# Reordering of the neighbour-count store, fold and degree matmuls in the tail of a two-layer graph-attention kernel

A Trainium2 kernel in raw Bass, reviewed for correctness before it was run.

## The reference

~~~python
import numpy as np
import jax
import jax.numpy as jnp
def _softmax(x, axis=-1):
    return jax.nn.softmax(x, axis=axis)
def _gelu(x):
    return jax.nn.gelu(x, approximate=True)
def _silu(x):
    return jax.nn.silu(x)
def _sigmoid(x):
    return jax.nn.sigmoid(x)
def _layernorm(x, axis=-1, eps=1e-05):
    m = jnp.mean(x, axis=axis, keepdims=True)
    v = jnp.var(x, axis=axis, keepdims=True)
    return (x - m) / jnp.sqrt(v + eps)
def _scatter_add(tgt, idx, src, axis=0):
    return tgt.at[idx].add(src)
def _segment_sum(src, seg, n):
    return jax.ops.segment_sum(src, seg, n)
kernel_name = 'mk_adj_seq_d2_adj_r2_df67eb'
def setup_inputs(seed: int=0):
    np.random.seed(seed)
    _w = jnp.asarray
    def _rec_inputs():
        import jax
        import jax.numpy as jnp
        _gk = jax.random.key(seed)
        x = -0.000929 + 1 * jax.random.normal(jax.random.fold_in(_gk, 1), (4096, 128), jnp.float32)
        _w = (1.0 + jnp.arange(4096, dtype=jnp.float32)) ** (-0.5)
        _w = _w / _w.mean()
        _pij = jnp.clip(0.00390625 * _w[:, None] * _w[None, :], 0.0, 1.0)
        _a = jax.random.uniform(jax.random.fold_in(_gk, 2), (4096, 4096)) < _pij
        _a = jnp.logical_or(_a, jnp.eye(4096, dtype=bool))
        adj = _a.astype(jnp.int32)
        return (x, adj)
    x, adj = _rec_inputs()
    def _L0_gnn_setup():
        import jax, jax.numpy as jnp
        import numpy as np
        DIM = 128
        HEADS = 8
        DIM_FF = 512
        N = 2048
        HEAD_DIM = DIM // HEADS
        SCALE = HEAD_DIM ** (-0.5)
        def layer_norm(x, gamma, beta, eps=1e-05):
            mu = jnp.mean(x, axis=-1, keepdims=True)
            var = jnp.var(x, axis=-1, keepdims=True)
            return (x - mu) * jax.lax.rsqrt(var + eps) * gamma + beta
        key = jax.random.key(seed)
        ks = jax.random.split(key, 8)
        x = jax.random.normal(ks[0], (N, DIM), dtype=jnp.float32)
        adj = jax.random.randint(ks[1], (N, N), 0, 2, dtype=jnp.int32)
        adj = adj.at[jnp.arange(N), jnp.arange(N)].set(1)
        s = 1.0 / np.sqrt(DIM)
        w_qkv = jax.random.normal(ks[2], (DIM, 3 * DIM), dtype=jnp.float32) * s
        w_proj = jax.random.normal(ks[3], (DIM, DIM), dtype=jnp.float32) * s
        b_proj = jnp.zeros((DIM,), jnp.float32)
        w1 = jax.random.normal(ks[4], (DIM, DIM_FF), dtype=jnp.float32) * s
        b1 = jnp.zeros((DIM_FF,), jnp.float32)
        w2 = jax.random.normal(ks[5], (DIM_FF, DIM), dtype=jnp.float32) / np.sqrt(DIM_FF)
        b2 = jnp.zeros((DIM,), jnp.float32)
        g1 = jnp.ones((DIM,), jnp.float32)
        be1 = jnp.zeros((DIM,), jnp.float32)
        g2 = jnp.ones((DIM,), jnp.float32)
        be2 = jnp.zeros((DIM,), jnp.float32)
        return {'x': x, 'adj': adj, 'w_qkv': w_qkv, 'w_proj': w_proj, 'b_proj': b_proj, 'w1': w1, 'b1': b1, 'w2': w2, 'b2': b2, 'g1': g1, 'be1': be1, 'g2': g2, 'be2': be2}
    _L0_gnn_all = _L0_gnn_setup()
    _L0_gnn_in = {k: v for k, v in _L0_gnn_all.items() if k in ('w_qkv', 'w_proj', 'b_proj', 'w1', 'b1', 'w2', 'b2', 'g1', 'be1', 'g2', 'be2')}
    del _L0_gnn_all
    def _L1_gnn_setup():
        import jax, jax.numpy as jnp
        import numpy as np
        N = 4096
        F = 128
        H = 64
        NEG = -9000000000000000.0
        EPS = 1e-05
        key = jax.random.key(seed)
        ks = jax.random.split(key, 6)
        x = jax.random.normal(ks[0], (N, F), jnp.float32)
        adj = jax.random.randint(ks[1], (N, N), 0, 2, jnp.int32)
        Wt = jax.random.normal(ks[2], (H, F), jnp.float32) * (1.0 / np.sqrt(F))
        bt = jnp.zeros((H,), jnp.float32)
        Wa = jax.random.normal(ks[3], (1, H), jnp.float32) * (1.0 / np.sqrt(H))
        ba = jnp.zeros((1,), jnp.float32)
        Wp = jax.random.normal(ks[4], (F, H), jnp.float32) * (1.0 / np.sqrt(H))
        bp = jnp.zeros((F,), jnp.float32)
        gamma = jnp.ones((F,), jnp.float32)
        beta = jnp.zeros((F,), jnp.float32)
        return dict(x=x, adj=adj, Wt=Wt, bt=bt, Wa=Wa, ba=ba, Wp=Wp, bp=bp, gamma=gamma, beta=beta)
    _L1_gnn_all = _L1_gnn_setup()
    _L1_gnn_in = {k: v for k, v in _L1_gnn_all.items() if k in ('Wt', 'bt', 'Wa', 'ba', 'Wp', 'bp', 'gamma', 'beta')}
    del _L1_gnn_all
    return {'x': x, 'adj': adj, 'L0_gnn_w_qkv': _L0_gnn_in['w_qkv'], 'L0_gnn_w_proj': _L0_gnn_in['w_proj'], 'L0_gnn_b_proj': _L0_gnn_in['b_proj'], 'L0_gnn_w1': _L0_gnn_in['w1'], 'L0_gnn_b1': _L0_gnn_in['b1'], 'L0_gnn_w2': _L0_gnn_in['w2'], 'L0_gnn_b2': _L0_gnn_in['b2'], 'L0_gnn_g1': _L0_gnn_in['g1'], 'L0_gnn_be1': _L0_gnn_in['be1'], 'L0_gnn_g2': _L0_gnn_in['g2'], 'L0_gnn_be2': _L0_gnn_in['be2'], 'L1_gnn_Wt': _L1_gnn_in['Wt'], 'L1_gnn_bt': _L1_gnn_in['bt'], 'L1_gnn_Wa': _L1_gnn_in['Wa'], 'L1_gnn_ba': _L1_gnn_in['ba'], 'L1_gnn_Wp': _L1_gnn_in['Wp'], 'L1_gnn_bp': _L1_gnn_in['bp'], 'L1_gnn_gamma': _L1_gnn_in['gamma'], 'L1_gnn_beta': _L1_gnn_in['beta']}
def reference(x, adj, L0_gnn_w_qkv, L0_gnn_w_proj, L0_gnn_b_proj, L0_gnn_w1, L0_gnn_b1, L0_gnn_w2, L0_gnn_b2, L0_gnn_g1, L0_gnn_be1, L0_gnn_g2, L0_gnn_be2, L1_gnn_Wt, L1_gnn_bt, L1_gnn_Wa, L1_gnn_ba, L1_gnn_Wp, L1_gnn_bp, L1_gnn_gamma, L1_gnn_beta):
    import jax
    import jax.numpy as jnp
    def _L0_gnn_ref(x, adj, w_qkv, w_proj, b_proj, w1, b1, w2, b2, g1, be1, g2, be2):
        import jax, jax.numpy as jnp
        import numpy as np
        DIM = 128
        HEADS = 8
        DIM_FF = 512
        N = 2048
        HEAD_DIM = DIM // HEADS
        SCALE = HEAD_DIM ** (-0.5)
        def layer_norm(x, gamma, beta, eps=1e-05):
            mu = jnp.mean(x, axis=-1, keepdims=True)
            var = jnp.var(x, axis=-1, keepdims=True)
            return (x - mu) * jax.lax.rsqrt(var + eps) * gamma + beta
        n = x.shape[0]
        qkv = layer_norm(x, g1, be1) @ w_qkv
        qkv = qkv.reshape(n, 3, HEADS, HEAD_DIM)
        q, k, v = (qkv[:, 0], qkv[:, 1], qkv[:, 2])
        scores = jnp.einsum('nhd,mhd->hnm', q, k) * SCALE
        mask = (adj != 0)[None, :, :]
        scores = jnp.where(mask, scores, -jnp.inf)
        attn = jax.nn.softmax(scores, axis=-1)
        out = jnp.einsum('hnm,mhd->nhd', attn, v).reshape(n, DIM)
        x = x + out @ w_proj + b_proj
        h2 = layer_norm(x, g2, be2)
        ff = jax.nn.gelu(h2 @ w1 + b1) @ w2 + b2
        return x + ff
    def _L1_gnn_ref(x, adj, Wt, bt, Wa, ba, Wp, bp, gamma, beta):
        import jax, jax.numpy as jnp
        import numpy as np
        N = 4096
        F = 128
        H = 64
        NEG = -9000000000000000.0
        EPS = 1e-05
        h = x @ Wt.T + bt
        s = jax.nn.leaky_relu(h @ Wa.T + ba, negative_slope=0.2)
        scores = jnp.where(adj > 0, s, jnp.float32(NEG))
        w = jax.nn.softmax(scores, axis=1)
        neighbor = w @ h
        tf = neighbor @ Wp.T + bp
        y = x + tf
        mu = jnp.mean(y, axis=-1, keepdims=True)
        var = jnp.var(y, axis=-1, keepdims=True)
        return gamma * (y - mu) * jax.lax.rsqrt(var + EPS) + beta
    x = _L0_gnn_ref(x, adj, L0_gnn_w_qkv, L0_gnn_w_proj, L0_gnn_b_proj, L0_gnn_w1, L0_gnn_b1, L0_gnn_w2, L0_gnn_b2, L0_gnn_g1, L0_gnn_be1, L0_gnn_g2, L0_gnn_be2)
    x = _L1_gnn_ref(x, adj, L1_gnn_Wt, L1_gnn_bt, L1_gnn_Wa, L1_gnn_ba, L1_gnn_Wp, L1_gnn_bp, L1_gnn_gamma, L1_gnn_beta)
    return x
_drawn_inputs = setup_inputs
def setup_inputs(seed=0):
    import zlib
    import numpy as np
    out = dict(_drawn_inputs(seed))
    spreads = {'L0_gnn_b_proj': (0.0, 0.1),
     'L0_gnn_b1': (0.0, 0.1),
     'L0_gnn_b2': (0.0, 0.1),
     'L0_gnn_g1': (1.0, 0.2),
     'L0_gnn_be1': (0.0, 0.1),
     'L0_gnn_g2': (1.0, 0.2),
     'L0_gnn_be2': (0.0, 0.1),
     'L1_gnn_bt': (0.0, 0.1),
     'L1_gnn_bp': (0.0, 0.1),
     'L1_gnn_gamma': (1.0, 0.2),
     'L1_gnn_beta': (0.0, 0.1)}
    factors = {}
    for name, (base, spread) in spreads.items():
        noise = np.random.default_rng([zlib.crc32(name.encode()), seed]).standard_normal(out[name].shape)
        drawn = base * np.exp(spread * noise) if base else spread * noise
        out[name] = jnp.asarray(drawn.astype(out[name].dtype))
    for name, factor in factors.items():
        out[name] = (out[name] * factor).astype(out[name].dtype)
    return out
~~~

## The kernel before

This version passed the check below.

Parts that the change does not touch are left out, as marked.

~~~python
from contextlib import ExitStack
import concourse.bass as bass
from concourse import mybir
F32 = mybir.dt.float32
BF16 = mybir.dt.bfloat16
I32 = mybir.dt.int32
ALU = mybir.AluOpType
ACT = mybir.ActivationFunctionType
AX = mybir.AxisListType
ds = bass.ds
P = 128
D = 128
H, HD = 8, 16
HG = H // 2
CH = 512
SUB = CH // P
VW = HD + 1
RT = 32
FF = 512
HID = 64
UNIT = 2.0 ** 40
BIG = 2.0 ** 60
NEG = -9000000000000000.0
SAFE = 66.0
EPS = 1e-5
SLOTS = 6
LEAD = 4
MRING = 8
MGROUP = 4
MAHEAD = 4
PREP = 2 * CH // P
def gnn_kernel(nc, x, adj, adj_t, wq_rows, wk_rows, wv, w_proj, b_proj, w1, b1, w2, b2, g1, be1, g2, be2,
               Wt, wt_t, bt, Wa, ba, wp2, bp, gamma, beta, out):
    N = x.shape[0]
    NT, NC = N // P, N // CH
    TLS = 2 * NC * NT
    TILES = NC * NT
    GROUPS = TILES // MGROUP
    SCALE = float(HD) ** -0.5
    m_dram = nc.dram_tensor("mask_t", (NC, P, NT, CH), BF16).ap()
    a_dram = nc.dram_tensor("attn_t", (NC, P, 2, CH), F32).ap()
    inv_dram = nc.dram_tensor("inverse_t", (NC, H, CH), F32).ap()
    d_dram = nc.dram_tensor("counts_t", (NC, P, MGROUP, CH), BF16).ap()
    shift_dram = nc.dram_tensor("shift_t", (3 * H, N), BF16).ap()
    with ExitStack() as ctx:
        def sb(name, shape, dt):
            return ctx.enter_context(nc.sbuf_tensor(name, shape, dt))
        def sem(name):
            return ctx.enter_context(nc.semaphore(name))
# ... lines 50 to 70 left out
        ps = ctx.enter_context(nc.psum_tensor("ps", [P, 8, CH], F32))
# ... lines 72 to 173 left out
        den, aw, ew = wb(SUB), wb(SUB), wb(SUB)
        counts_sb = [wb(MGROUP * CH // 2).bitcast(BF16).rearrange("p (t q) -> p t q", q=CH) for _ in range(2)]
        BANK_A, BANK_B = (0, 3), (1, 4)
        NM = FF // P
        HALF = NT // 2
        ERING = 5
        B_FF, B_OUT, B_ACC, B_TURN, B_HID, B_PROJ = 0, 2, 3, 5, 6, 7
        counted, counts_stored = sem("counted"), sem("counts_stored")
        counts_in = [sem("counts_in0"), sem("counts_in1")]
        tail_in = sem("tail_in")
        acc_in = [sem("acc_in0"), sem("acc_in1")]
# ... lines 185 to 202 left out
        b_copied, s_made = sem("b_copied"), sem("s_made")
        folded, low_summed, deg_done = sem("folded"), sem("low_summed"), sem("deg_done")
        y_done = sem("y_done")
        den_step, x2c_made, y_step, scaled = sem("den_step"), sem("x2c_made"), sem("y_step"), sem("scaled")
        yr_added, yr_made = sem("yr_added"), sem("yr_made")
        out_made, out_stored = sem("out_made"), [sem("out_stored0"), sem("out_stored1")]
        turns = [0, 2, 1] + list(range(3, 2 * NC))
        def per_row(v, n=D):
            return v.rearrange("p (a d) -> p a d", a=1).to_broadcast([P, SUB, n])
        def by_tile(b, n=D):
            return ps[:, b, 0:SUB * n].rearrange("p (s d) -> p s d", s=SUB)
        def y_bank(s):
            b, at = (B_OUT, s * D) if s < 2 else (B_HID, P + (s - 2) * D)
            return ps[:, b, at:at + D]
        def proj_bank(c):
            return B_PROJ if c > 0 else B_FF + 1
        LOADED = 16 * 4
        def load_sums(sp, c):
            if c >= 2:
                sp.wait_ge(attT_made, c - 1)
                sp.wait_ge(xb_made, c - 1)
            for g in range(2):
                rows_of = a_dram[c, :, g, :].rearrange("(h r) n -> h r n", r=RT)
                sp.dma_start(outs[c % 2][g * HG * HD:(g + 1) * HG * HD, 0, :], rows_of[:, 0:HD, :])\
                    .then_inc(acc_in[c % 2], 16)
            sp.dma_start(outs[c % 2][:, 1, :], inv_dram[c].rearrange("h (a n) -> h a n", a=1).to_broadcast([H, HD, CH]))\
                .then_inc(acc_in[c % 2], 16)
            sp.dma_start(xr[c % 2][:, :, :], x[c * CH:(c + 1) * CH, :].rearrange("(s p) d -> p s d", p=P))\
                .then_inc(acc_in[c % 2], 16)
        def load_head_sums(sp, c):
            sp.wait_ge(acc_stored, 32 * (c + 1))
            if c > 0:
                sp.wait_ge(inverse_stored, 16 * c)
            for g in range(2):
                rows_of = a_dram[c % NC, :, g, :].rearrange("(h r) (s n) -> h r s n", r=RT, s=HD)
                for hh in range(HG):
                    at = (g * HG + hh) * HD
                    sp.dma_start(head_sums[at:at + HD, :], rows_of[hh, HD, :, :]).then_inc(sums_in, 16)
        def store_inverse(sp, c):
            sp.wait_ge(inverted, c + 1)
            sp.dma_start(inv_dram[c % NC].rearrange("h (s n) -> (h s) n", s=HD), head_sums[:, :])\
                .then_inc(inverse_stored, 16)
        def invert(dve, c):
            dve.wait_ge(sums_in, 16 * H * (c + 1))
            nc.vector.reciprocal(head_sums[:, :], head_sums[:, :]).then_inc(inverted, 1)
        def load_edges(sp, i):
            if i >= ERING:
                sp.wait_ge(edges_used, i - ERING + 1)
            j, half = turns[i] // 2, turns[i] % 2
            sp.dma_start(edges[:, i % ERING, :, :], m_dram[j, :, half * HALF:(half + 1) * HALF, :])\
                .then_inc(edges_in[i % ERING], 16)
        def load_counts(sp, j):
            if j >= 2:
                sp.wait_ge(deg_done, j - 1)
            sp.dma_start(counts_sb[j % 2], d_dram[j, :, :, :]).then_inc(counts_in[j % 2], 16)
        def tail_parameters(sp):
            for dst, src in ((w1_sb, w1), (w2_sb[:, :, :], w2.rearrange("(m p) d -> p m d", p=P)),
                             (wp_sb, w_proj), (wp2_sb, wp2), (wt_aug[:, 0:HID], wt_t), (wt_raw[0:HID, :], Wt),
                             (wa_c[0:HID, :], Wa.rearrange("a b -> b a"))):
                sp.dma_start(dst, src).then_inc(tail_in, 16)
            for r, v in ((bproj_r, b_proj), (b2_r, b2), (bp_r, bp), (gamma_r, gamma), (beta_r, beta),
                         (bt_r[:, 0:HID], bt), (wa_r, Wa.rearrange("a b -> (a b)")), (ba_r, ba)):
                sp.dma_start(r, v.rearrange("(a n) -> a n", a=1).to_broadcast([P, v.shape[0]])).then_inc(tail_in, 16)
            for m in range(NM):
                sp.dma_start(b1_c[:, m:m + 1], b1[m * P:(m + 1) * P].rearrange("(p a) -> p a", a=1))\
                    .then_inc(tail_in, 16)
            for dst, src in ((g2_c, g2), (be2_c, be2)):
                sp.dma_start(dst, src.rearrange("(p a) -> p a", a=1)).then_inc(tail_in, 16)
        N_TAIL_IN = 16 * (17 + NM)
        def tail_sync(sp, R, store_counts):
            for u in range(2):
                sp.wait_ge(mask_stored[u], 16 * (GROUPS // 2) * R)
                sp.wait_ge(adj_loaded[u], 16 * (GROUPS // 2) * R)
            store_counts(NC * R - 1)
            sp.wait_ge(inverse_stored, 16 * (NC * R - 1))
            load_sums(sp, 0)
            load_sums(sp, 1)
            for g in range(2):
                sp.wait_ge(acc_copied[g], NC * R)
                sp.dma_start(a_dram[NC - 1, :, g, :], acc_sb[:, g, :]).then_inc(acc_stored, 16)
            load_sums(sp, 2)
            load_head_sums(sp, NC * R - 1)
            sp.wait_ge(scored, TLS * R)
            load_edges(sp, 0)
            load_sums(sp, 3)
            load_edges(sp, 1)
            load_sums(sp, 4)
            store_inverse(sp, NC * R - 1)
            load_sums(sp, 5)
            load_edges(sp, 2)
            load_sums(sp, 6)
            load_edges(sp, 3)
            sp.wait_ge(inverse_stored, 16 * NC * R)
            load_sums(sp, NC - 1)
            load_edges(sp, 4)
            sp.wait_ge(counts_stored, 16 * NC * R)
            load_counts(sp, 0)
            load_counts(sp, 1)
            for n in range(ERING, 2 * NC):
                load_edges(sp, n)
                if n % 2 == 1 and n // 2 < NC:
                    load_counts(sp, n // 2)
            for u in range(2):
                sp.wait_ge(out_stored[u], 16 * NC)
        def tail_gpsimd(pool, R):
            pool.wait_ge(tail_in, N_TAIL_IN)
            pool.wait_ge(scored, TLS * R)
            def input_bias(c):
                pool.wait_ge(acc_in[c % 2], LOADED * (c // 2 + 1))
                if c >= 2:
                    pool.wait_ge(x1_made, c - 1)
                nc.gpsimd.tensor_tensor(xb[c % 2], xr[c % 2], per_row(bproj_r), ALU.add).then_inc(xb_made, 1)
            def root(c):
                pool.wait_ge(eps2_added, c + 1)
                nc.gpsimd.tensor_tensor(rstd2, rstd2, cols[:, 8:9].to_broadcast([P, SUB]), ALU.pow)\
                    .then_inc(rstd2_made, 1)
            def x1_bias(c):
                pool.wait_ge(x1_made, c + 1)
                if c == 0:
                    pool.wait_ge(h2_made, 1)
                elif c >= 2:
                    pool.wait_ge(x2_made, c - 1)
                nc.gpsimd.tensor_tensor(x1b[c % 2], x1[c % 2], per_row(b2_r), ALU.add).then_inc(x1b_made, 1)
            def x2_bias(c):
                pool.wait_ge(x2_made, c + 1)
                nc.gpsimd.tensor_tensor(x2_sb[:, c * SUB:(c + 1) * SUB, :], x2, per_row(bp_r), ALU.add)\
                    .then_inc(x2b_made, 1)
            def hidden_sum(c):
                pool.wait_ge(hid_made, c + 1)
                if c == 0:
                    pool.wait_ge(hsum_zeroed, 1)
                else:
                    pool.wait_ge(hsum_made, c)
                nc.gpsimd.tensor_tensor(hsum, hsum, hid[:, :, 0:HID], ALU.add).then_inc(hsum_made, 1)
            input_bias(0)
            nc.gpsimd.memset(onesf, 1.0)
            nc.gpsimd.memset(hsum, 0.0).then_inc(hsum_zeroed, 1)
            input_bias(1)
            root(0)
            x1_bias(0)
            for i in range(NC):
                if i + 1 < NC:
                    root(i + 1)
                    x1_bias(i + 1)
                if i + 2 < NC:
                    input_bias(i + 2)
                x2_bias(i)
                if i >= 1:
                    hidden_sum(i - 1)
            hidden_sum(NC - 1)
            def fold_counts(j):
                c = counts_sb[j % 2]
                pool.wait_ge(counts_in[j % 2], 16 * (j // 2 + 1))
                nc.gpsimd.tensor_tensor(c[:, 0:2, :], c[:, 0:2, :], c[:, 2:4, :], ALU.add).then_inc(folded, 1)
                pool.wait_ge(folded, 2 * j + 1)
                nc.gpsimd.tensor_tensor(c[:, 0, :], c[:, 0, :], c[:, 1, :], ALU.add).then_inc(folded, 1)
            fold_counts(0)
            fold_counts(1)
            for n in range(NC + 1):
                at = slice(0, SUB) if n < NC - 1 else slice(2 * (n - NC + 1), 2 * (n - NC + 1) + 2)
                pool.wait_ge(yr_added, n + 1)
                nc.gpsimd.tensor_tensor(yrs[:, at], yrs[:, at], cols[:, 8:9].to_broadcast([P, at.stop - at.start]),
                                        ALU.pow).then_inc(yr_made, 1)
                if n + 2 < NC:
                    fold_counts(n + 2)
        def tail_scalar(act, R):
            act.wait_ge(tail_in, N_TAIL_IN)
            nc.scalar.activation(small[:, 7, 0:1], cols[:, 9:10], ACT.Gelu_apprx_tanh).then_inc(warmed, 1)
            def turned_h2(c):
                act.wait_ge(h2_turned, c + 1)
                if c >= 1:
                    act.wait_ge(ff1_done, NM * c)
                nc.scalar.activation(h2T, ps[:, B_TURN, :], ACT.Identity, bias=be2_c, scale=g2_c)\
                    .then_inc(h2T_made, 1)
            def gelu(c, m):
                act.wait_ge(ff1_done, NM * c + m + 1)
                if c >= 1:
                    act.wait_ge(ff2_done, c)
                nc.scalar.activation(ff[:, m, :], ps[:, B_FF + m % 2, :], ACT.Gelu_apprx_tanh,
                                     bias=b1_c[:, m:m + 1]).then_inc(gelu_made, 1)
            def turned_x2(c):
                act.wait_ge(x2_turned, c + 1)
                if c >= 1:
                    act.wait_ge(hid_done, c)
                nc.scalar.activation(x2T, ps[:, B_HID, :], ACT.Copy).then_inc(x2T_made, 1)
            def hidden_high(c):
                act.wait_ge(hid_made, c + 1)
                nc.scalar.activation(h3[:, c * SUB:(c + 1) * SUB, 0:HID], hid[:, :, 0:HID], ACT.Copy)\
                    .then_inc(h_hi_made, 1)
            def hidden_middle(c):
                act.wait_ge(h_rest_made, c + 1)
                nc.scalar.activation(h3[:, c * SUB:(c + 1) * SUB, HID:2 * HID], rest_h, ACT.Copy)\
                    .then_inc(h_mid_made, 1)
            act.wait_ge(wa_made, 1)
            nc.scalar.activation(wt_aug[:, HID:HID + 1], ps[:, B_HID, 0:1], ACT.Copy).then_inc(wa_copied, 1)
            turned_h2(0)
            for i in range(NC):
                gelu(i, 0)
                gelu(i, 1)
                if i >= 2:
                    hidden_middle(i - 2)
                gelu(i, 2)
                gelu(i, 3)
                if i >= 1:
                    turned_x2(i - 1)
                if i + 1 < NC:
                    turned_h2(i + 1)
                if i >= 1:
                    hidden_high(i - 1)
            hidden_middle(NC - 2)
            turned_x2(NC - 1)
            hidden_high(NC - 1)
            hidden_middle(NC - 1)
            act.wait_ge(row_step, 2)
            nc.scalar.activation(e1, e1, ACT.Exp)
            nc.scalar.activation(e0, e0, ACT.Exp).then_inc(e_made, 1)
            def low_sums(j):
                act.wait_ge(low_summed, j + 1)
                if j > 0:
                    act.wait_ge(s_made, 2 * j)
                nc.scalar.activation(b_sb, ps[:, BANK_B[j % 2], :], ACT.Copy).then_inc(b_copied, 1)
            def store(j):
                for u in range(2):
                    at = j * CH + u * CH // 2
                    act.wait_ge(out_made, 2 * j + u + 1)
                    act.dma_start(out[at:at + CH // 2, :].rearrange("(s p) d -> p s d", p=P),
                                  y_out[j % 2][:, 2 * u:2 * u + 2, :]).then_inc(out_stored[j % 2], 16)
# ... lines 430 to 439 left out
        def tail_vector(dve, R, copy_acc):
# ... lines 441 to 443 left out
            dve.wait_ge(bt_step, 1)
            nc.vector.tensor_reduce(bt_r[:, HID:HID + 1], small[:, 0:4, :], AX.XY, ALU.add).then_inc(bt_step, 1)
            dve.wait_ge(bt_step, 2)
            nc.vector.tensor_tensor(bt_r[:, HID:HID + 1], bt_r[:, HID:HID + 1], ba_r, ALU.add).then_inc(bt_step, 1)
            def normalise_att(c):
                dve.wait_ge(acc_in[c % 2], LOADED * (c // 2 + 1))
# ... lines 450 to 453 left out
            def first_sum(c):
                dve.wait_ge(projected, c + 1)
                dve.wait_ge(xb_made, c + 1)
                if c >= 2:
                    dve.wait_ge(x1b_made, c - 1)
                    dve.wait_ge(h2_made, c - 1)
                nc.vector.tensor_tensor(x1[c % 2], by_tile(proj_bank(c)), xb[c % 2], ALU.add).then_inc(x1_made, 1)
                dve.wait_ge(x1_made, c + 1)
                for s in range(SUB):
# ... lines 463 to 469 left out
                if c >= 1:
                    dve.wait_ge(h2_made, c)
                nc.vector.tensor_scalar(rstd2, mv2[:, :, 1], EPS, None, ALU.add).then_inc(eps2_added, 1)
            def normalise_x1(c):
                dve.wait_ge(rstd2_made, c + 1)
# ... lines 475 to 480 left out
            def second_sum(c):
                dve.wait_ge(ff2_done, c + 1)
                dve.wait_ge(x1b_made, c + 1)
                if c >= 1:
                    dve.wait_ge(x2_turned, c)
                    dve.wait_ge(x2b_made, c)
                nc.vector.tensor_tensor(x2, by_tile(B_OUT), x1b[c % 2], ALU.add).then_inc(x2_made, 1)
            def hidden(c):
                dve.wait_ge(hid_done, c + 1)
                dve.wait_ge(bt_step, 3)
                if c >= 1:
                    dve.wait_ge(hsum_made, c)
                    dve.wait_ge(h_lo_made, c)
                nc.vector.tensor_tensor(hid, by_tile(B_HID, HID + 1), per_row(bt_r, HID + 1), ALU.add)\
                    .then_inc(hid_made, 1)
            def hidden_parts(c):
# ... lines 497 to 536 left out
            nc.vector.tensor_tensor(e1, s_row, mx, ALU.subtract)
            nc.vector.tensor_scalar(e0, mx, -1.0, NEG, ALU.mult, ALU.add).then_inc(row_step, 1)
            dve.wait_ge(e_made, 1)
            nc.vector.tensor_tensor(e1, e1, e0, ALU.subtract).then_inc(row_step, 1)
            dve.wait_ge(row_step, 3)
            def add_parts(j):
                for u in range(2):
# ... lines 544 to 546 left out
                    if j > 0:
                        dve.wait_ge(y_done, 2 * j - 1 + u)
                    nc.vector.tensor_tensor(s_sb[:, at], ps[:, BANK_A[j % 2], at], b_sb[:, at], ALU.add)\
                        .then_inc(s_made, 1)
            def weights(j):
                at = slice(j * SUB, (j + 1) * SUB)
                dve.wait_ge(deg_done, j + 1)
                if j > 0:
                    dve.wait_ge(y_step, 6 * j)
                nc.vector.tensor_tensor(den, ps[:, B_HID, 0:SUB], e1[:, at], ALU.mult).then_inc(den_step, 1)
                dve.wait_ge(den_step, 4 * j + 1)
                nc.vector.scalar_tensor_tensor(out=den, in0=e0[:, at], scalar=float(N), in1=den,
                                               op0=ALU.mult, op1=ALU.add).then_inc(den_step, 1)
                dve.wait_ge(den_step, 4 * j + 2)
                nc.vector.reciprocal(den, den).then_inc(den_step, 1)
                dve.wait_ge(den_step, 4 * j + 3)
                nc.vector.tensor_tensor(ew, e0[:, at], den, ALU.mult)
                nc.vector.tensor_tensor(aw, e1[:, at], den, ALU.mult).then_inc(den_step, 1)
                dve.wait_ge(den_step, 4 * j + 4)
                if j == 0:
                    dve.wait_ge(csw_made, 1)
                for s in range(SUB):
                    last = nc.vector.scalar_tensor_tensor(out=x2c[:, s, :], in0=csum_w, scalar=ew[:, s:s + 1],
                                                          in1=x2_sb[:, j * SUB + s, :], op0=ALU.mult, op1=ALU.add)
                last.then_inc(x2c_made, 1)
            def residual(j, u):
# ... lines 573 to 576 left out
                for s in range(2 * u, 2 * u + 2):
                    last = nc.vector.scalar_tensor_tensor(out=y[:, s, :], in0=y_bank(s),
                                                          scalar=aw[:, s:s + 1], in1=x2c[:, s, :],
                                                          op0=ALU.mult, op1=ALU.add)
                last.then_inc(y_step, 1)
                dve.wait_ge(y_step, 6 * j + 3 * u + 1)
                for s in range(2 * u, 2 * u + 2):
                    last = nc.vector.bn_stats(ybn[:, s, :], y[:, s, :])
                last.then_inc(y_step, 1)
                dve.wait_ge(y_step, 6 * j + 3 * u + 2)
                for s in range(2 * u, 2 * u + 2):
                    last = nc.vector.bn_aggr(ymv[:, s, :], ybn[:, s, :])
                last.then_inc(y_step, 1)
            def add_eps(j, at):
                dve.wait_ge(y_step, 6 * j + 3 * (at.stop // 2))
                if j > 0:
                    dve.wait_ge(out_made, 2 * j)
                nc.vector.tensor_scalar(yrs[:, at], ymv[:, at, 1], EPS, None, ALU.add).then_inc(yr_added, 1)
            def finish(j, at, n):
                for s in range(at.start, at.stop):
# ... lines 597 to 603 left out
                for s in range(at.start, at.stop):
                    last = nc.vector.scalar_tensor_tensor(out=y_out[j % 2][:, s, :], in0=y[:, s, :], scalar=yrs[:, s:s + 1],
                                                          in1=beta_r, op0=ALU.mult, op1=ALU.add)
                    if s % 2 == 1:
                        last.then_inc(out_made, 1)
# ... lines 609 to 622 left out
        def tail_tensor(pe, R, products):
# ... lines 624 to 661 left out
                pe.wait_ge(gelu_made, NM * c + NM)
                if c >= 1:
                    pe.wait_ge(x2_made, c)
                for s in range(SUB):
                    for m in range(NM):
                        last = nc.tensor.matmul(ps[:, B_OUT, s * D:(s + 1) * D],
                                                ff[:, m, s * P:(s + 1) * P], w2_sb[:, m, :],
                                                start=m == 0, stop=m == NM - 1)
                last.then_inc(ff2_done, 1)
            def hidden(c):
                pe.wait_ge(x2T_made, c + 1)
                for s in range(SUB):
                    last = nc.tensor.matmul(ps[:, B_HID, s * (HID + 1):(s + 1) * (HID + 1)],
                                            x2T[:, s * P:(s + 1) * P], wt_aug[:, 0:HID + 1], start=True, stop=True)
                last.then_inc(hid_done, 1)
            products(TLS * R - 4)
            products(TLS * R - 3)
            project(0)
            products(TLS * R - 2)
            products(TLS * R - 1)
            pe.wait_ge(acc_copied[0], NC * R)
            nc.tensor.matmul(ps[:, B_HID, 0:1], wt_raw[0:HID, :], wa_c[0:HID, :], start=True, stop=True)\
                .then_inc(wa_made, 1)
            turn_h2(0)
            for i in range(NC):
                if i + 1 < NC:
                    project(i + 1)
                ff1(i, (0, 1, 2, 3))
                if i >= 1:
                    turn_x2(i - 1)
                ff2(i)
                if i + 1 < NC:
                    turn_h2(i + 1)
                if i >= 1:
                    hidden(i - 1)
            def sums_low(i):
                n = turns[i]
                j, half = n // 2, n % 2
                pe.wait_ge(edges_in[i % ERING], 16 * (i // ERING + 1))
                if half == 0 and j >= 2:
                    pe.wait_ge(b_copied, j - 1)
                for t in range(half * HALF, (half + 1) * HALF):
                    r = (t % 2) * HID
                    last = nc.tensor.matmul(ps[r:r + HID, BANK_B[j % 2], :], h3[:, t, 2 * HID:3 * HID],
                                            edges[:, i % ERING, t % HALF, :], start=t < 2, stop=t >= NT - 2)
                if half == 1:
                    last.then_inc(low_summed, 1)
            def sums_high(i):
                n = turns[i]
                j, half = n // 2, n % 2
                if half == 0 and j >= 2:
                    pe.wait_ge(s_made, 2 * j - 2)
                for t in range(half * HALF, (half + 1) * HALF):
                    last = nc.tensor.matmul(ps[:, BANK_A[j % 2], :], h3[:, t, 0:2 * HID],
                                            edges[:, i % ERING, t % HALF, :], start=t == 0, stop=t == NT - 1)
                last.then_inc(edges_used, 1)
            def column_sums():
                pe.wait_ge(hsum_made, NC)
                pe.wait_ge(x2_made, NC)
                for s in range(SUB):
                    last = nc.tensor.matmul(ps[0:HID, B_OUT, 0:P], hsum[:, s, :], onesf,
                                            start=s == 0, stop=s == SUB - 1)
                last.then_inc(cs_done, 1)
            def project_columns():
                pe.wait_ge(cs_copied, 1)
                nc.tensor.matmul(ps[:, B_OUT, P:2 * P], csT[0:HID, :], wp2_sb[0:HID, :], start=True, stop=True)\
                    .then_inc(csw_done, 1)
            def degrees(j):
                pe.wait_ge(folded, 2 * j + 2)
                if j > 0:
                    pe.wait_ge(y_step, 6 * j - 2)
                for s in range(SUB):
                    last = nc.tensor.matmul(ps[:, B_HID, s:s + 1], counts_sb[j % 2][:, 0, s * P:(s + 1) * P],
                                            one_col[:, 0:1], start=True, stop=True)
                last.then_inc(deg_done, 1)
            def project_sums(j):
                for u in range(2):
                    pe.wait_ge(s_made, 2 * j + u + 1)
                    if u == 1:
                        pe.wait_ge(den_step, 4 * j + 1)
                    elif j == 0:
                        pe.wait_ge(csw_made, 1)
                    else:
                        pe.wait_ge(y_step, 6 * j - 5)
                    for s in range(2 * u, 2 * u + 2):
                        last = nc.tensor.matmul(y_bank(s), s_sb[:, s * P:(s + 1) * P], wp2_sb,
                                                start=True, stop=True)
                    last.then_inc(y_done, 1)
            pe.wait_ge(h_lo_made, NC // 2)
            pe.wait_ge(gelu_made, NM * NC)
            pe.wait_ge(x1_made, NC)
            sums_low(0)
            turn_x2(NC - 1)
            sums_high(0)
            hidden(NC - 1)
            sums_low(1)
            sums_high(1)
            pe.wait_ge(h_lo_made, NC)
            sums_low(2)
            column_sums()
            degrees(0)
            sums_high(2)
            project_columns()
            sums_low(3)
            project_sums(0)
            degrees(1)
            sums_high(3)
            for j in range(2, NC):
                sums_low(2 * j)
                project_sums(j - 1)
                sums_high(2 * j)
                sums_low(2 * j + 1)
                degrees(j)
                sums_high(2 * j + 1)
            project_sums(NC - 1)
        block = ctx.enter_context(nc.Block())
        gm_used = [0]
        def gm_part(n):
            gm_used[0] += n
            return pool_words[:, gm_used[0] - n:gm_used[0]]
        gm_adj = gm_part(N).bitcast(I32)
        gm_mask = gm_part(N // 2).bitcast(BF16)
        gm_s = gm_part(N)
        gm_q = gm_part(6 * P // 2).bitcast(BF16).rearrange("p (g i q) -> p g i q", g=2, i=3)
        gm_c = gm_part(2 * H).rearrange("p (a h) -> p a h", h=H)
        gm_c3 = gm_part(2 * H).bitcast(BF16)[:, 0:3 * H].rearrange("p (a h) -> p a h", h=H)
        gm_ct = gm_part(P // 2).bitcast(BF16)
        gm_loaded = sem("gm_loaded")
        gm_converted = sem("gm_converted")
        gm_scored = sem("gm_scored")
        gm_masked = sem("gm_masked")
        gm_maxed = sem("gm_maxed")
        gm_split = sem("gm_split")
        gm_turned = sem("gm_turned")
        gm_copied = sem("gm_copied")
        gm_stored = sem("gm_stored")
        gm_zeroed = sem("gm_zeroed")
        gm_phase = sem("gm_phase")
        def maximum_sync(sp):
            sp.sem_inc(gm_stored, 16)
            with sp.Fori(0, NT) as T:
# ... lines 803 to 816 left out
        def maximum_vector(dve):
            nc.vector.memset(q_shift[:, :, :], 0.0).then_inc(gm_zeroed, 1)
            dve.sem_inc(gm_maxed, 1)
            with dve.Fori(0, NT) as T:
# ... lines 821 to 826 left out
                for h in range(H):
                    dve.wait_ge(gm_scored, T * H + h + 1)
                    dve.wait_ge(gm_maxed, T * H + h + 1)
                    nc.vector.tensor_tensor(gm_s, ps[:, 0:NC, :].rearrange("p b n -> p (b n)"), gm_mask,
                                            ALU.add).then_inc(gm_masked, 1)
                    dve.wait_ge(gm_masked, T * H + h + 1)
                    nc.vector.tensor_reduce(gm_c[:, 0, h:h + 1], gm_s, AX.X, ALU.max, negate=True)\
# ... lines 834 to 868 left out
        BOUND_STEP = 2 * NT + 8 * 4 * NC + 16
# ... lines 870 to 898 left out
        def _(sp):
# ... lines 900 to 909 left out
            def store_mask(G):
                sp.wait_ge(mask_made, MGROUP * (G + 1))
                c, t, at = G * MGROUP // NT % NC, G * MGROUP % NT, (G % 2) * MGROUP
                sp.dma_start(m_dram[c, :, t:t + MGROUP, :], m01[:, at:at + MGROUP, :])\
                    .then_inc(mask_stored[G % 2], 16)
            def store_counts(c):
                sp.wait_ge(counted, 16 * (NT // MGROUP) * (c + 1))
                sp.dma_start(d_dram[c % NC, :, :, :], counts[:, :, :]).then_inc(counts_stored, 16)
# ... lines 918 to 931 left out
            for G in range(GROUPS):
# ... lines 933 to 941 left out
                if G >= per_chunk and G % per_chunk == 0:
                    store_counts(G // per_chunk - 1)
                if G >= per_chunk and G % per_chunk == 1:
                    store_acc(G // per_chunk - 1)
# ... lines 946 to 949 left out
            def second(sp):
                store_counts(NC - 1)
                store_acc(NC - 1)
                load_head_sums(sp, NC - 1)
# ... lines 954 to 963 left out
                for G in range(GROUPS, 2 * GROUPS):
# ... lines 965 to 967 left out
                    if G >= GROUPS + per_chunk and G % per_chunk == 0:
                        store_counts(G // per_chunk - 1)
                    if G >= GROUPS + per_chunk and G % per_chunk == 1:
                        store_acc(G // per_chunk - 1)
# ... lines 972 to 975 left out
            def tail(sp, R):
                tail_sync(sp, R, store_counts)
            ends(sp, tail, second)
        @block.gpsimd
        def _(pool):
# ... lines 981 to 1028 left out
            def add_square(j, i):
                pool.wait_ge(sq_made, 4 * j + i + 1)
                nc.gpsimd.tensor_tensor(sq_sum[:, i, :], sq_sum[:, i, :], sq, ALU.add).then_inc(summed, 1)
            norm_steps = [(square, 0, i) for i in range(4)]
            norm_steps += [(f, j, i) for j in range(1, NC) for i in range(4) for f in (square, add_square)]
            def count(G):
# ... lines 1035 to 1043 left out
                else:
                    copy = pool.dma_start(counts[:, :, :], m01[:, at:at + MGROUP, :], accum_op=ALU.add)
                copy.then_inc(counted, 16)
            def make_mask(X):
                G = X // MGROUP
# ... lines 1049 to 1194 left out
        def _(dve):
            def statistics(j):
# ... lines 1197 to 1209 left out
                if j >= 2:
                    nc.vector.tensor_scalar(neg_mu[:, j % 3, :], mv[:, j % 3, :, 0], -1.0, None, ALU.mult)
                nc.vector.tensor_scalar(rstd[:, j % 3, :], mv[:, j % 3, :, 1], EPS, None, ALU.add)\
                    .then_inc(eps_added, 1)
            def normalise(j):
# ... lines 1215 to 1221 left out
            def key_rests(j):
                if j > 0:
                    dve.wait_ge(k_lo_made, 2 * j)
                for g in range(2):
                    b = 2 + g if j == 0 else pair_bank(PREP * (j - 1) + 3, g)
                    dve.wait_ge(k_hi_made, 2 * j + g + 1)
                    nc.vector.scalar_tensor_tensor(out=rest_k[:, g, :], in0=k_hi[:, g, :], scalar=cols[:, 3:4],
                                                   in1=ps[:, b, :], op0=ALU.mult, op1=ALU.add)\
                        .then_inc(k_rest_made, 1)
            def query_rests(j):
                at = slice(j * CH, j * CH + CH)
                for g in range(2):
# ... lines 1234 to 1237 left out
                    nc.vector.scalar_tensor_tensor(out=rest_q[:, g, :], in0=q_pack[:, g, 0, at], scalar=cols[:, 2:3],
                                                   in1=ps[:, b, :], op0=ALU.mult, op1=ALU.add)\
                        .then_inc(q_rest_made, 1)
            def key_low(j, g):
                at = slice(j * CH, j * CH + CH)
                dve.wait_ge(k_mid_made, 2 * j + g + 1)
                nc.vector.scalar_tensor_tensor(out=k_pack[:, g, 1, at], in0=k_pack[:, g, 0, at],
                                               scalar=cols[:, 3:4], in1=rest_k[:, g, :],
                                               op0=ALU.mult, op1=ALU.add).then_inc(k_lo_made, 1)
            def pre_mask(k, hh, n):
                b = bank(k, hh)
# ... lines 1249 to 1254 left out
                nc.vector.scalar_tensor_tensor(out=pr, in0=m.to_broadcast([P, n, CH]), scalar=1.0,
                                               in1=ps[:, b:b + n, :], op0=ALU.subtract, op1=ALU.add)\
                    .then_inc(premasked, 1)
            def copy_acc(c, g):
# ... lines 1259 to 1291 left out
            for a in range(2):
                last = nc.vector.tensor_reduce(cols[:, 2 + a:3 + a],
                                               identf[:, :].rearrange("p (h a d) -> p h a d", h=HG, a=2)[:, :, a, :],
                                               AX.XY, ALU.add, negate=True)
            last.then_inc(signs_made, 1)
            normalise(0)
# ... lines 1298 to 1473 left out
_INS = ["x", "adj", "adj_t", "wq_rows", "wk_rows", "wv", "L0_gnn_w_proj", "L0_gnn_b_proj", "L0_gnn_w1", "L0_gnn_b1",
        "L0_gnn_w2", "L0_gnn_b2", "L0_gnn_g1", "L0_gnn_be1", "L0_gnn_g2", "L0_gnn_be2", "L1_gnn_Wt", "wt_t",
        "L1_gnn_bt", "L1_gnn_Wa", "L1_gnn_ba", "wp2", "L1_gnn_bp", "L1_gnn_gamma", "L1_gnn_beta"]
def kernel(**inputs):
# ... lines 1478 to 1493 left out
    args = [nc.dram_tensor(name, a.shape, mybir.dt.from_np(a.dtype), kind="ExternalInput").ap()
            for name, a in arrays.items()]
    out = nc.dram_tensor("out_0", arrays["in_x"].shape, F32, kind="ExternalOutput").ap()
# ... lines 1497 to 1499 left out
~~~

## The change

The change takes the neighbour-count work off the critical path of the tail. The SP queue starts the first two loads of the attention sums before it waits for the last counts. GpSimd folds the first chunk's counts before the last layer-1 sums. The degree matmuls wait only until the previous degrees have been read out of their PSUM columns, so TensorE no longer stands behind the residual pass of the previous chunk.

~~~diff
--- before.py
+++ after.py
@@ -272,12 +272,12 @@
         def tail_sync(sp, R, store_counts):
             for u in range(2):
                 sp.wait_ge(mask_stored[u], 16 * (GROUPS // 2) * R)
                 sp.wait_ge(adj_loaded[u], 16 * (GROUPS // 2) * R)
-            store_counts(NC * R - 1)
             sp.wait_ge(inverse_stored, 16 * (NC * R - 1))
             load_sums(sp, 0)
             load_sums(sp, 1)
+            store_counts(NC * R - 1)
             for g in range(2):
                 sp.wait_ge(acc_copied[g], NC * R)
                 sp.dma_start(a_dram[NC - 1, :, g, :], acc_sb[:, g, :]).then_inc(acc_stored, 16)
             load_sums(sp, 2)
@@ -333,8 +333,14 @@
                     pool.wait_ge(hsum_zeroed, 1)
                 else:
                     pool.wait_ge(hsum_made, c)
                 nc.gpsimd.tensor_tensor(hsum, hsum, hid[:, :, 0:HID], ALU.add).then_inc(hsum_made, 1)
+            def fold_counts(j):
+                c = counts_sb[j % 2]
+                pool.wait_ge(counts_in[j % 2], 16 * (j // 2 + 1))
+                nc.gpsimd.tensor_tensor(c[:, 0:2, :], c[:, 0:2, :], c[:, 2:4, :], ALU.add).then_inc(folded, 1)
+                pool.wait_ge(folded, 2 * j + 1)
+                nc.gpsimd.tensor_tensor(c[:, 0, :], c[:, 0, :], c[:, 1, :], ALU.add).then_inc(folded, 1)
             input_bias(0)
             nc.gpsimd.memset(onesf, 1.0)
             nc.gpsimd.memset(hsum, 0.0).then_inc(hsum_zeroed, 1)
             input_bias(1)
@@ -345,19 +351,14 @@
                     root(i + 1)
                     x1_bias(i + 1)
                 if i + 2 < NC:
                     input_bias(i + 2)
+                if i == NC - 1:
+                    fold_counts(0)
                 x2_bias(i)
                 if i >= 1:
                     hidden_sum(i - 1)
             hidden_sum(NC - 1)
-            def fold_counts(j):
-                c = counts_sb[j % 2]
-                pool.wait_ge(counts_in[j % 2], 16 * (j // 2 + 1))
-                nc.gpsimd.tensor_tensor(c[:, 0:2, :], c[:, 0:2, :], c[:, 2:4, :], ALU.add).then_inc(folded, 1)
-                pool.wait_ge(folded, 2 * j + 1)
-                nc.gpsimd.tensor_tensor(c[:, 0, :], c[:, 0, :], c[:, 1, :], ALU.add).then_inc(folded, 1)
-            fold_counts(0)
             fold_counts(1)
             for n in range(NC + 1):
                 at = slice(0, SUB) if n < NC - 1 else slice(2 * (n - NC + 1), 2 * (n - NC + 1) + 2)
                 pool.wait_ge(yr_added, n + 1)
@@ -728,9 +729,9 @@
                     .then_inc(csw_done, 1)
             def degrees(j):
                 pe.wait_ge(folded, 2 * j + 2)
                 if j > 0:
-                    pe.wait_ge(y_step, 6 * j - 2)
+                    pe.wait_ge(den_step, 4 * j - 3)
                 for s in range(SUB):
                     last = nc.tensor.matmul(ps[:, B_HID, s:s + 1], counts_sb[j % 2][:, 0, s * P:(s + 1) * P],
                                             one_col[:, 0:1], start=True, stop=True)
                 last.then_inc(deg_done, 1)
~~~

## The check

The check is the build for the chip, then a run in the instruction-level simulator with its race detector on. The run must end, and the outputs must be finite and agree with the reference within bounds. The ways it can end:

A. it passes
B. a data race: two accesses to the same memory (SBUF, PSUM or DRAM) that nothing orders, a PSUM bank conflict among them
C. a semaphore race: a wait that different increments can meet, or an increment or clear that is not ordered with a wait and can change what the wait sees
D. deadlock or hang: instructions wait on each other for ever, whether the build finds the cycle, the simulator stops, or the run times out
E. NaN or inf turns up in an output or on the way
F. wrong values: finite, but they differ from the reference by more than the check allows
G. a read of memory that was never written or still holds another tile's data, or an access out of bounds
H. the build refuses the kernel: no space, an operand or instruction that the hardware rules do not allow, or a check of the builder such as low-precision accumulation
I. the chip stops the program with an error

## The review, before the run

Sizes used: N = 4096, NC = 8, NT = 32, SUB = 4, MGROUP = 4.

**Degree matmuls and bank 6 (highest risk).** `degrees(j)` writes `ps[:, B_HID, s:s + 1]`, which is bank 6, columns 0 to 3, on all 128 partitions. `y_bank(s)` for s = 2 and 3 is also bank 6, at columns 128 to 383. `project_sums(j)` with u = 1 writes those columns, and `residual(j, 1)` reads them on VectorE through `in0=y_bank(s)`.

The old wait was `y_step >= 6j - 2`. Since 6j - 2 = 6(j-1) + 3 + 1, it is the increment after the VectorE read in `residual(j-1, 1)`. The new wait is `den_step >= 4j - 3` = 4(j-1) + 1. That covers only the read of columns 0 to 3 by `weights(j-1)`.

For j = 1 the TensorE order is `project_sums(0)`, `degrees(1)`, `sums_high(3)`. The wait is `den_step >= 1`, which `project_sums(0)` already needed for u = 1, so it adds nothing. The other wait, `folded >= 4`, comes from GpSimd after `counts_in[1]`. Neither follows `residual(0, 1)`, which can start only once `y_done` reaches 2, just before `degrees(1)` on TensorE. So a TensorE write and a VectorE read of bank 6 are unordered.

For j >= 2, `fold_counts(j)` follows `yr_added >= j - 1`, which is `add_eps(j-2)`. The load behind it follows `deg_done >= j - 1`. Both reach back to chunk j-2 or to earlier degrees, not to `residual(j-1, 1)`. `sums_high(2j)` and `sums_low(2j+1)` add elapsed time but no wait on that read.

The columns are disjoint, so the bytes do not overlap. The Trainium skill's PSUM page says two engines on the same bank and 32-partition quadrant collide even at different columns. The kernel respected this elsewhere: `pe.wait_ge(den_step, 4 * j + 1)` before u = 1 keeps TensorE out of bank 6 while `weights(j)` reads columns 0 to 3.

**Overwrite of y_bank(2) and y_bank(3) by the next chunk.** Safe. `project_sums(j)` with u = 1 waits for `den_step >= 4j + 1`, and `weights(j)` waits for `y_step >= 6j` first.

**Accumulation bits.** Safe. The degree and y matmuls are single groups with start and stop. Clearing bits leaves the y data in place.

**degrees(0) against hidden(7).** Safe. `column_sums` runs first on TensorE and waits for `hsum_made >= 8`, which follows `hid_made = 8`, the last VectorE read of bank 6 in that phase.

**Earlier fold_counts(0).** Its input needs `counts_in[0] >= 16`. On SP, everything before `load_counts(0)` needs at most `xb_made >= 6` and `attT_made >= 6`, from `load_sums(7)`. GpSimd issues `input_bias(5)` at i = 3, well before it blocks at i = 7. `hidden_sum(6)` and VectorE's `hidden(7)` are delayed, but there is no cycle. `folded` still rises 1, 2, 3, 4 in order, so the internal wait `2j + 1` holds.

**counts_sb reuse.** Safe. `load_counts(2)` waits for `deg_done >= 1`, and `counts_in` has one semaphore per slot.

**Later store_counts.** `counted` still needs 128 per chunk (8 DMAs of 16), and `counts_stored >= 16*NC*R` still precedes `load_counts(0)`. The final `store_counts` waits only on work GpSimd issued before its tail, so it adds no cycle.

**Earlier load_sums(0) and load_sums(1).** Their DRAM sources are ordered by `inverse_stored >= 16*(NC*R - 1)`. They no longer follow the last accumulating count DMA, which reads `m01`. If `outs` or `xr` shared memory with `m01`, this would be a second race. The allocations are not shown. The `mask_stored` and `adj_loaded` waits still cover the mask stores and adjacency staging.

**Numerics and shapes.** Unchanged: same operands, dtypes and arithmetic order.

The place that deserves the least trust is `pe.wait_ge(den_step, 4 * j - 3)` in `degrees`. It guards columns where the hazard is the bank.

Chances: A 0.20, B 0.72, C 0.01, D 0.03, E 0.01, F 0.01, G 0.01, H 0.005, I 0.005.

Forecast: B

## The result

The version failed with a data race.

~~~text
PsumBankConflict: PSUM bank conflict (core 0): DVE READ(ps) and the earlier PE WRITE(ps) both use PSUM bank 6, partitions 0-31, and nothing orders them: the earlier instruction is PE instruction #8713 and engine DVE is only synchronized with PE instructions through #8709. Two engines may not access one 2048-byte PSUM bank within the same 32-partition quadrant at the same time, reads included and whether or not their bytes overlap (here partitions 0-127 on PE and 0-127 on DVE): the bank is one single-ported RAM per partition and the hardware does not arbitrate. On trn2 the NEFF runs to completion and NRT reports TRAINIUM_NC_ERROR_TYPE_PSUM_COLLISION (NRT_EXEC_COMPLETED_WITH_ERR, code 1004), a colliding read can return corrupted data and a colliding Activation or DVE write is mostly dropped; measured for every pairing of a PE write, an Activation read or write and a DVE read or write in one block, clean across quadrants and across banks. Order the two with a semaphore wait, or put them on different banks. (neuron-cc's scheduler fences such pairs, in a pass concourse does not run; Tile serializes the accesses to each PSUM bank.)
Prior Instruction I-35403 :  PE Matmult out=[dt.float32@ps_set+3075:[[4096, 128], [1, 1]]] in=[dt.bfloat16@one_col_set:[[32, 128], [1, 1]], dt.bfloat16@m01_set+2432:[[4096, 128], [1, 128]]] start_tensor_calc=True stop_tensor_calc=True tile_size=(128, 128) tile_position=(0, 0)  update:S[deg_done]++1
Current Instruction I-18841 : DVE TensorScalarPtr wait:S[y_done]>=2 out=[dt.float32@v_sb_set+1792:[[4352, 128], [1, 128]]] in=[dt.float32@ps_set+3200:[[4096, 128], [1, 128]], dt.float32@v_sb_set+3370:[[4352, 128], [1, 1]], dt.float32@v_sb_set+1280:[[4352, 128], [1, 128]]] op0=AluOpType.mult reverse0=False op1=AluOpType.add reverse1=False apply_transpose=False is_tensor_scalar_addr=False is_scalar_tensor_tensor=True is_tensor_tensor_scan=False negate_second_output=False 
~~~

## The repair

A later version passed the same check. Against the failing version:

~~~diff
--- before.py
+++ after.py
@@ -548,19 +548,19 @@
                     if j > 0:
                         dve.wait_ge(y_done, 2 * j - 1 + u)
                     nc.vector.tensor_tensor(s_sb[:, at], ps[:, BANK_A[j % 2], at], b_sb[:, at], ALU.add)\
                         .then_inc(s_made, 1)
             def weights(j):
                 at = slice(j * SUB, (j + 1) * SUB)
                 dve.wait_ge(deg_done, j + 1)
                 if j > 0:
                     dve.wait_ge(y_step, 6 * j)
-                nc.vector.tensor_tensor(den, ps[:, B_HID, 0:SUB], e1[:, at], ALU.mult).then_inc(den_step, 1)
+                nc.vector.tensor_tensor(den, ps[:, B_TURN, 0:SUB], e1[:, at], ALU.mult).then_inc(den_step, 1)
                 dve.wait_ge(den_step, 4 * j + 1)
                 nc.vector.scalar_tensor_tensor(out=den, in0=e0[:, at], scalar=float(N), in1=den,
                                                op0=ALU.mult, op1=ALU.add).then_inc(den_step, 1)
                 dve.wait_ge(den_step, 4 * j + 2)
                 nc.vector.reciprocal(den, den).then_inc(den_step, 1)
                 dve.wait_ge(den_step, 4 * j + 3)
                 nc.vector.tensor_tensor(ew, e0[:, at], den, ALU.mult)
                 nc.vector.tensor_tensor(aw, e1[:, at], den, ALU.mult).then_inc(den_step, 1)
                 dve.wait_ge(den_step, 4 * j + 4)
@@ -726,26 +726,26 @@
             def project_columns():
                 pe.wait_ge(cs_copied, 1)
                 nc.tensor.matmul(ps[:, B_OUT, P:2 * P], csT[0:HID, :], wp2_sb[0:HID, :], start=True, stop=True)\
                     .then_inc(csw_done, 1)
             def degrees(j):
                 pe.wait_ge(folded, 2 * j + 2)
                 if j > 0:
                     pe.wait_ge(den_step, 4 * j - 3)
                 for s in range(SUB):
-                    last = nc.tensor.matmul(ps[:, B_HID, s:s + 1], counts_sb[j % 2][:, 0, s * P:(s + 1) * P],
+                    last = nc.tensor.matmul(ps[:, B_TURN, s:s + 1], counts_sb[j % 2][:, 0, s * P:(s + 1) * P],
                                             one_col[:, 0:1], start=True, stop=True)
                 last.then_inc(deg_done, 1)
             def project_sums(j):
                 for u in range(2):
                     pe.wait_ge(s_made, 2 * j + u + 1)
-                    if u == 1:
-                        pe.wait_ge(den_step, 4 * j + 1)
+                    if u == 1 and j > 0:
+                        pe.wait_ge(y_step, 6 * j - 2)
                     elif j == 0:
                         pe.wait_ge(csw_made, 1)
                     else:
                         pe.wait_ge(y_step, 6 * j - 5)
                     for s in range(2 * u, 2 * u + 2):
                         last = nc.tensor.matmul(y_bank(s), s_sb[:, s * P:(s + 1) * P], wp2_sb,
                                                 start=True, stop=True)
                     last.then_inc(y_done, 1)
             pe.wait_ge(h_lo_made, NC // 2)
~~~

## Which parts matter

Each of these was run through the same check:

- only the part of the repair at lines 557 to 557 (from `nc.vector.tensor_tensor(den, ps[:, B_HID, 0:SUB], e1[:, at], ALU.mult)`) of the failing version: failed with a data race, as before
- only the part of the repair at lines 735 to 735 (from `last = nc.tensor.matmul(ps[:, B_HID, s:s + 1], counts_sb[j % 2][:, 0, `) of the failing version: gave wrong values ("output 0 (4096, 128): relative error 1.237e+00 (under 2e-2 is asked for); farthest at (1026, 110): -4.352290153503418 for 4.602982521057129")
- only the part of the repair at lines 741 to 742 (from `if u == 1:`) of the failing version: failed with a data race, as before
- the repair without its part at lines 557 to 557 (from `nc.vector.tensor_tensor(den, ps[:, B_HID, 0:SUB], e1[:, at], ALU.mult)`) of the failing version: gave wrong values ("output 0 (4096, 128): relative error 1.237e+00 (under 2e-2 is asked for); farthest at (1026, 110): -4.352290153503418 for 4.602982521057129")
- the repair without its part at lines 735 to 735 (from `last = nc.tensor.matmul(ps[:, B_HID, s:s + 1], counts_sb[j % 2][:, 0, `) of the failing version: failed with a data race, as before
- the repair without its part at lines 741 to 742 (from `if u == 1:`) of the failing version: passed the check

## Why

**The fault.** `degrees(j)` had its wait changed from `pe.wait_ge(y_step, 6 * j - 2)` to `pe.wait_ge(den_step, 4 * j - 3)`. It writes `ps[:, B_HID, s:s + 1]`, which is bank 6, columns 0 to 3. `y_bank(s)` for s = 2 and 3 is also in bank 6, at columns 128 to 383, and `residual(j, 1)` reads it on VectorE.

`y_step` rises six times per chunk, three per half. So 6j - 2 = 6(j-1) + 4 comes right after `residual(j-1, 1)` has read both `y_bank` slices. The new value, 4j - 3 = 4(j-1) + 1, comes right after `weights(j-1)` has read columns 0 to 3. The new wait protects those four columns, but no longer the other readers of the bank.

**How the message comes about.**
- The write is at `ps_set+3075`. Since 3075 = 6·512 + 3, it is bank 6, column 3: the last matmul of a `degrees` call, s = 3, which carries `deg_done`.
- The read is at `ps_set+3200`, which is bank 6, column 128: `y_bank(2)`. Its wait `S[y_done]>=2` is met by the end of `project_sums(0)`, so it is in `residual(0, 1)`.
- On TensorE, `project_sums(0)` is followed directly by `degrees(1)`. VectorE is synchronised through #8709, the matmul that takes `y_done` to 2. The four matmuls of `degrees(1)` are then #8710 to #8713, and #8713 is the one named.

At j = 1 the new wait is `den_step >= 1`, which `project_sums(0)` had already demanded for u = 1. The other wait, `folded >= 4`, depends on `fold_counts(1)`, which waits for nothing in `residual(0, 1)`. So nothing orders the pair.

**The repair.** Two lines do the work, and only together. Line 735 moves the degree matmuls to `B_TURN`, bank 5. Line 557 makes `weights` read them there.
- Line 735 alone removes the race but gives wrong values (relative error 1.237e+00). `weights` then still reads columns 0 to 3 of bank 6, where `degrees` no longer writes. The repair without line 557 gives the same figures.
- Line 557 alone leaves the write in bank 6 and races as before. So does the repair without line 735.

This is a cure. `BANK_A`, `BANK_B`, `B_OUT` and `y_bank` use banks 0 to 4 and 6. The earlier use of bank 5, read by `turned_h2`, is over: TensorE waits for `gelu_made` at `NM * NC` first, and ScalarE issues the last `turned_h2` before the last `gelu` calls. In bank 5, the wait `den_step >= 4j - 3` covers the previous read by `weights`, and `deg_done >= j + 1` orders the next read after the write.

Lines 741 to 742 do not touch this fault. Alone they race as before, and the repair without them passes. They replace the wait for `weights(j)` before u = 1, which sharing bank 6 had required, with a direct wait, for j > 0, for the previous chunk's read of `y_bank(2)` and `y_bank(3)`.

The moved `store_counts` and the earlier `fold_counts(0)` stay in the passing version, so they are not the cause.

**Not settled.** Restoring only the old `y_step` wait should also order the pair, at the cost of the overlap sought; not run. The output names one conflict, so whether later chunks conflict too is not shown, though the same wait offers no order there.

## On a chip

The fault can show on a chip if the two accesses overlap in time. The Trainium skill's PSUM page reports that a TensorE write and a VectorE access in one bank and quadrant raise a collision even at disjoint columns, that the run ends with status 1004, and that colliding reads mostly return wrong data. How often these two overlap on a chip is not shown.

## The review in hindsight

The review was right on both the letter and the place. The deciding step was to turn both waits into events: 6j - 2 as the read in `residual(j-1, 1)`, and 4j - 3 as the read in `weights(j-1)`. It then tried j = 1 and found that `den_step >= 1` "adds nothing" after `project_sums(0)`, which is the pair the tool named.

It also judged the hazard by bank instead of by column, with the existing `pe.wait_ge(den_step, 4 * j + 1)` before u = 1 as evidence that the kernel had to do so. Its finding that the earlier `fold_counts(0)` and the later `store_counts` are safe agrees with the passing version, which keeps both.

## What to carry to other kernels

When a wait in front of a PSUM write is relaxed, list every other engine's access to that bank and quadrant, not only the readers of the columns written. Translate the old and the new semaphore values into the instructions that raise them, and see which reads the old value covered and the new one does not. If the earlier start is wanted, one option is to move the small result to a bank that is idle in that phase. Check the accesses and waits of the new bank in the same way, and move the writer and the reader together: here, moving only the writer removed the race and gave wrong values.
